# A change to a kernel

A Trainium2 kernel in raw Bass. Each change is traced through the code before it is run; then its result is given, and at the end why.

## The inputs

From the reference program:

~~~python
kernel_name = 'mk_flamingo_gated_d1_seqx_r4_f5b802'
~~~

The reference program's inputs, by name, type and shape:

~~~text
x: float32 [4, 512, 512]
ctx_512: float32 [4, 512, 128]
g_xattn: float32 [1]
g_ffn: float32 [1]
L0_xattn_Wq: float32 [128, 128]
L0_xattn_Wk: float32 [128, 128]
L0_xattn_gamma_raw: float32 []
L0_ffn_gate_w: float32 [8, 512]
L0_ffn_w1: float32 [8, 1024, 512]
L0_ffn_w2: float32 [8, 512, 1024]
L0_ffn_w3: float32 [8, 1024, 512]
~~~

## The kernel

This version passes the check below. Parts that the changes do not touch are left out, as marked.

~~~python
from contextlib import ExitStack
import concourse.bass as bass
from concourse import mybir
F32 = mybir.dt.float32
F32R = mybir.dt.float32r
BF16 = mybir.dt.bfloat16
F16 = mybir.dt.float16
I8 = mybir.dt.int8
I32 = mybir.dt.int32
U32 = mybir.dt.uint32
ALU = mybir.AluOpType
ACT = mybir.ActivationFunctionType
# ... lines 13 to 22 left out
E, I = 8, 1024
DC = D // P
IC = I // P
COLS = 512
# ... lines 27 to 50 left out
PAIR_COLS = 2 * P
WIDE_COLS = PAIR_COLS + P // 2
PAIR_TILES = ((0, P), (P, P))
WIDE_TILES = PAIR_TILES + ((PAIR_COLS, P // 2),)
# ... lines 55 to 57 left out
FIRST, END, PAIR_TURN, WIDE_AT, THIRD_AT, WIDE_TURN, FRESH_AT, WIDE_SO_FAR, WIDE_IN_ALL = range(9)
ENTRIES, ENTRY_ROW = 9, 12
def build(nc, x, xT, ctxT, wq_rows, wk_rows, gateT, weights, gains, out):
# ... lines 61 to 69 left out
    with stack:
# ... lines 71 to 94 left out
        S = front[:, 0:TILES * N].rearrange("p (t n) -> p t n", n=N)
# ... lines 96 to 154 left out
        weighed = rank8[:, :, :].rearrange("p (i k) e -> p i k e", k=2)
        mask = sb("mask", [P, PAIR, E], BF16, part1)
        before = sb("before", [P, 3, E], BF16, part1)
        mask_sum = sb("mask_sum", [P, E], F32, part1)
        region_row = sb("region_row", [P, PAIR, E], F32, part1)
        place_of = weighed
        place_f = sb("place_f", [P, PAIR, 2], F32, part1)
        place_i = sb("place_i", [P, PAIR, 2], I32, part1)
        column_i = sb("column_i", [P, PAIR, 2], I32, part1)
        column = sb("column", [P, 2, PAIR, 2], F32, part1)
        slot = sb("slot", [P, 2, PAIR, 2], F32, part1)
        early_slot = sb("early_slot", [P, PAIR], F32, part1)
        meta = sb("meta", [P, B, TB, ROW - D], F32, part1)
        from_one = sb("from_one", [P, 2 * P], F16, part1)
        columns = sb("columns", [P, PLACES], F16, part1)
        number_h = sb("number_h", [P, TILES], F16, part1)
        number = sb("number", [P, TILES], F32, part1)
        pad_row = sb("pad_row", [P, 3], F32, part1)
        padding = sb("padding", [P, 1], F32, part1)
        least = sb("least", [P, E], F32, part1)
        early_row = sb("early_row", [P, 1], F32, part1)
        blk_i = sb("blk_i", [P, E], I32, part1)
        blk_j = sb("blk_j", [P, E], I32, part1)
        blk_f = sb("blk_f", [P, E], F32, part1)
        blk_1 = sb("blk_1", [P, E], F32, part1)
        part1.close()
        xtile = sb("xtile", [P, ROW])
        xT_hi = sb("xT_hi", [P, DC, P], F32R)
        xT_lo = sb("xT_lo", [P, DC, P], F32R)
        act_g = sb("act_g", [P, 2, COLS])
        h = sb("h", [P, 2, COLS])
        hT_hi = sb("hT_hi", [P, 2, COLS], F32R)
        hT_lo = sb("hT_lo", [P, 2, COLS], F32R)
        y = sb("y", [P, D])
        w_hi.append(sb("w2_hi", [P, OPS, OPW], F32R))
        w2_lo = sb("w2_lo", [P, OPS, OPW], F32R)
        w_lo.append(sb("w1_lo", [P, OPS, OPW], F32R))
        w_lo.append(w2_lo)
        x_body = sb("x_body", [P, 3, ROW])
        y_body = sb("y_body", [P, 2, D])
        xT_body_hi = sb("xT_body_hi", [P, DC, WIDE_COLS], F32R)
        xT_body_lo = sb("xT_body_lo", [P, DC, WIDE_COLS], F32R)
        ctx_sb = work[:, 0:2048].rearrange("p (b n) -> p b n", b=B)
        base_score = wk[:, :].rearrange("p (t e) -> p t e", e=E)
        wqk = scratch[:, 0:P]
        ones = scratch[:, P:2 * P]
        sim_stats = scratch[:, 2 * P:2 * P + 6 * TILES].rearrange("p (b i s) -> p b i s", b=B, s=6)
        pads = scratch[:, 512:512 + 3 * ROW].rearrange("p (j n) -> p j n", j=3)
        pad = pads[:, 0, :]
        xT_in_raw = [raw[:, 1 + k // 2, DC * N * (k % 2):DC * N * (k % 2 + 1)].rearrange("p (c n) -> p c n", c=DC) for k in range(B)]
        QT = [work[:, 2048 + N * k:2048 + N * (k + 1)] for k in range(B)]
        flags = [work[:, 4096 + 256 * k:4352 + 256 * k].bitcast(BF16) for k in range(ON_VECTOR)]
        signs = [work[:, 4864 + 128 * k:4992 + 128 * k].bitcast(I8) for k in range(2 * (HALF - ON_VECTOR))]
        over = [work[:, 4096 + 256 * k:4352 + 256 * k].bitcast(BF16) for k in range(HALF)]
        over += [raw[:, 2, 256 * k:256 * (k + 1)].bitcast(BF16) for k in range(HALF)]
        squares_x = raw[:, 2, TILES * P:TILES * P + TB * N].rearrange("p (i n) -> p i n", n=N)
        left_over = work[:, 4096:4096 + N]
        A_at = [scratch[:, 0:2048], work[:, 2048:4096], work[:, 0:2048], work[:, 2048:4096]]
        A = [at.rearrange("p (i n) -> p i n", i=TB) for at in A_at]
        routing = [scratch, xb[:, 2:4, :, :].rearrange("p b i n -> p (b i n)")]
        SLOTS = PICKS * P // 2
        in_slot = [r[:, 0:SLOTS].bitcast(F16).rearrange("p (m s) -> p m s", s=P) for r in routing]
        in_column = [r[:, SLOTS:SLOTS + PICKS * PLACES // 2].bitcast(F16).rearrange("p (m c) -> p m c", m=PICKS) for r in routing]
        early_hot = [in_slot[k][:, 0:PAIR, :] for k in (0, 0, 1)]
        squares = [scratch[:, 0:TB * N].rearrange("p (i n) -> p i n", n=N), A[2]]
        turned = [scratch[0:E, TB * N + N * k:TB * N + N * (k + 1)] for k in range(2)] + [S[0:E, 3 * TB + k, :] for k in range(2)]
        table_f = scratch[:, SCRATCH - ENTRIES * E:SCRATCH]
        over_half_f, odd_f, wide, over_half, odd = (scratch[:, SCRATCH - (ENTRIES + k) * E:SCRATCH - (ENTRIES + k - 1) * E] for k in range(1, 6))
        over_half, odd = over_half.bitcast(I32), odd.bitcast(I32)
        body_rows = scratch[:, TB * N:TB * N + E * BODY_ROWS]
        row_shift = scratch[:, TB * N + E * BODY_ROWS:TB * N + E * BODY_ROWS + 3 * PLACES].rearrange("p (j c) -> p j c", j=3)
        by_chunk = [[w[:, :, :].rearrange("p k (c w m) -> p k c w m", c=DC, w=2) for w in ws] for ws in (w_hi[0:2], w_lo[0:2])]
        by_rows = [w[:, :, :].rearrange("p k (c n) -> p k c n", c=DC) for w in (*w_hi[0:2], *w_lo[0:2])]
        raw_by_rows = [raw[:, q, :].rearrange("p (k c n) -> p k c n", k=OPS, c=DC) for q in range(2)]
        h_chunk_hi = hT_hi[:, :, :].rearrange("p s n -> p (s n)")
        h_chunk_lo = hT_lo[:, :, :].rearrange("p s n -> p (s n)")
        y_tiles = [y[:, :], y_body[:, 0, :], y_body[:, 1, :]]
        token_i = meta[:, :, :, TOKEN - D].bitcast(I32)
        even = [S[:, TB * k:TB * (k + 1), :] for k in (0, 1, 2, 1)]
        bank = [stack.enter_context(nc.psum_tensor(f"bank{k}", [P, COLS], F32)) for k in range(8)]
# ... lines 235 to 241 stand in the diff
        scores_ps = [bank[k][:, 128:128 + PAIR * E].rearrange("p (i e) -> p i e", e=E) for k in (7, 5)]
        rank_ps = [bank[k][:, 0:PAIR * E].rearrange("p (i e) -> p i e", e=E) for k in (7, 5)]
        early_ps = bank[7][:, PAIR * E:PAIR * E + 1]
        total_ps = bank[5][:, PAIR * E:PAIR * E + E]
        early_row_ps = bank[7][:, 96:98]
        turned_ps = [bank[k][0:E, :] for k in (4, 6, 4, 6)]
        rows_ps = bank[6][:, 0:PLACES]
        wqk_in, gate_in, gain_in_s = sem("wqk_in"), sem("gate_in"), sem("gain_in_s")
        ctx_in = [sem(f"ctx_in{b}") for b in range(B)]
        x_in = [sem(f"x_in{b}") for b in range(B)]
        xT_in = [sem(f"xT_in{b}") for b in range(B)]
        raw_in = [sem(f"raw_in{q}") for q in range(GROUPS)]
        raw_in_0 = [sem(f"raw_in_0_{q}") for q in range(GROUPS)]
        hi_in = [sem(f"hi_in{q}") for q in range(2)]
        consts = sem("consts")
        wqk_mm, wqk_set = sem("wqk_mm"), sem("wqk_set")
        qk_mm, qk_out, sim_mm, sim_out = sem("qk_mm"), sem("qk_out"), sem("sim_mm"), sem("sim_out")
        sim_moments, sd_set = sem("sim_moments"), sem("sd_set")
        probe_set = [sem("probe_set0"), sem("probe_set1")]
        act_counted = [sem("act_counted0"), sem("act_counted1")]
        probe_final, masked_set = sem("probe_final"), sem("masked_set")
        flag_set, sign_set = sem("flag_set"), sem("sign_set")
        top8_set = sem("top8_set")
        settled_set, settled_mm, thr_set = sem("settled_set"), sem("settled_mm"), sem("thr_set")
        gains_act, gains_set = sem("gains_act"), sem("gains_set")
        mean_x_set, spread_x_set, base_set = sem("mean_x_set"), sem("spread_x_set"), sem("base_set")
        ln1_set, ln2_set, third_added, blank_in = sem("ln1_set"), sem("ln2_set"), sem("third_added"), sem("blank_in")
        sig_set, A_set, AA_mm, x1_set = sem("sig_set"), sem("A_set"), sem("AA_mm"), sem("x1_set")
        x1_stored = [sem(f"x1_stored{b}") for b in range(B)]
        x1_found, meta_found = [sem(f"x1_found{b}") for b in range(B)], [sem(f"meta_found{q}") for q in range(2)]
        scores_mm, meta_set = sem("scores_mm"), sem("meta_set")
        turned_mm, turned_out = sem("turned_mm"), sem("turned_out")
        gate_sums, gate_set, base_mm, base_out, even_out = sem("gate_sums"), sem("gate_set"), sem("base_mm"), sem("base_out"), sem("even_out")
        ones_set, mean_set, spread_set = sem("ones_set"), sem("mean_set"), sem("spread_set")
        lead_set, share_set, mask_set, rank_mm = sem("lead_set"), sem("share_set"), sem("mask_set"), sem("rank_mm")
        place_set, slot_set, column_set, rows_mm = sem("place_set"), sem("slot_set"), sem("column_set"), sem("rows_mm")
        early_hot_set, early_row_mm, early_row_set = sem("early_hot_set"), sem("early_row_mm"), sem("early_row_set")
        table_set, pool_step = sem("table_set"), sem("pool_step")
        hi_set = [sem(f"hi_set{q}") for q in range(GROUPS)]
        lo_set = [sem(f"lo_set{q}") for q in range(GROUPS)]
        xtile_free, y_out = sem("xtile_free"), sem("y_out")
        xtile_in, xn_set, xT_mm, xhi_set, xT_set = sem("xtile_in"), sem("xn_set"), sem("xT_mm"), sem("xhi_set"), sem("xT_set")
        gate_mm, piece_done = [sem("gate_mm0"), sem("gate_mm1")], [sem(f"piece_done{q}") for q in range(GROUPS)]
        silu_set, h_set = [sem("silu_set0"), sem("silu_set1")], [sem("h_set0"), sem("h_set1")]
        hT_mm, hhi_set = [sem("hT_mm0"), sem("hT_mm1")], [sem("hhi_set0"), sem("hhi_set1")]
        hT_set = [sem("hT_set0"), sem("hT_set1")]
        y_set, y_added = sem("y_set"), sem("y_added")
        more_pads_in = sem("more_pads_in")
        rows_set, x_body_in, x_body_set = sem("rows_set"), sem("x_body_in"), sem("x_body_set")
        x_body_mm, x_last_mm, x_body_hi, xT_body_set = sem("x_body_mm"), sem("x_last_mm"), sem("x_body_hi"), sem("xT_body_set")
        gate_chunk_mm, up_chunk_mm, y_chunk_mm = sem("gate_chunk_mm"), sem("up_chunk_mm"), sem("y_chunk_mm")
        silu_chunk, h_chunk, h_chunk_high, h_chunk_set = sem("silu_chunk"), sem("h_chunk"), sem("h_chunk_high"), sem("h_chunk_set")
        def entries(eng, e, needed=(FIRST,)):
            _, values = nc.values_load_multi_w_load_instructions(table[0:1, bass.ds(e * ENTRY_ROW, ENTRIES)], engines=[eng.engine], min_val=0, max_val=MOST,
                                                                   skip_runtime_bounds_check_because="tabulate() counts bodies, of which there are fewer than MOST")
            bounded = {FIRST: MOST - 1, WIDE_SO_FAR: E}
            return [nc.s_assert_within(v, 0, bounded[k]) if k in needed else v for k, v in enumerate(values)]
        block = stack.enter_context(nc.Block())
        @block.sync
        def _(sp):
            sp.dma_start(wq[:, :], wq_rows).then_inc(wqk_in, 16)
            sp.dma_start(wk[:, :], wk_rows).then_inc(wqk_in, 16)
            for b in range(B):
                sp.dma_start(ctx_sb[:, b, :], ctxT[:, b, :]).then_inc(ctx_in[b], 16)
            sp.dma_start(gate_w[:, :, :], gateT).then_inc(gate_in, 16)
            for b in range(B):
                sp.dma_start(xT_in_raw[b], xT[b]).then_inc(xT_in[b], 16)
            for b in range(B):
                sp.dma_start(xb[:, b, :, :], x_tiles[b]).then_inc(x_in[b], 16)
            sp.dma_start(raw[:, 0, :], w_groups[0, 0]).then_inc(raw_in_0[0], 16)
            sp.wait_ge(consts, 1)
            sp.dma_start(found[P + PAIR * P:P + TOKENS, :].rearrange("(i p) d -> p i d", p=P),
                         pad.unsqueeze(1).to_broadcast([P, PAIR, ROW])).then_inc(blank_in, 16)
            sp.wait_ge(base_mm, B)
            sp.dma_start(raw[:, 1, :], w_groups[0, 1]).then_inc(raw_in_0[1], 16)
            sp.wait_ge(masked_set, TILES)
            sp.wait_ge(spread_x_set, B)
            sp.dma_start(raw[:, 2, :], w_groups[0, 2]).then_inc(raw_in_0[2], 16)
            def store_x1(b):
                sp.wait_ge(x1_set, TB * (b + 1))
# ... lines 322 to 345 left out
        def _(pool):
# ... lines 347 to 486 left out
            with pool.Fori(0, E) as e:
                of = entries(pool, e)
                wide_at = of[WIDE_AT]
                with pool.Fori(of[FIRST], of[END]) as n:
                    nth = pool.snap(n + 1)
                    gather_body(nth)
                    with pool.If(n == 0):
                        pool.nop()
                    with pool.Else():
                        add_body(n + WRITTEN)
                        with pool.If(n == of[THIRD_AT]):
                            add_tile(2, P // 2, third_added)
                        with pool.Else():
# ... lines 500 to 504 left out
            with pool.If(entries(pool, E - 1, ())[WIDE_AT] < MOST):
                add_tile(2, P // 2, third_added)
            with pool.Else():
# ... lines 508 to 512 left out
        def _(pe):
# ... lines 514 to 628 left out
            def transpose_x(n, into=X_BANK):
                pe.wait_ge(xn_set, n)
                for c in range(DC):
                    last = nc.tensor.transpose(bank[into][:, c * P:(c + 1) * P], xtile[:, c * P:(c + 1) * P], ident[:, :])
                last.then_inc(xT_mm, 1)
            def first_layer(s, which, c):
                into = (GATE if which == 0 else UP)[s]
                last = three(bank[into][:, :].rearrange("p (k m) -> p k m", k=OPS), xT_hi[:, c, :], xT_lo[:, c, :],
                             by_chunk[0][s][:, :, c, which, :], by_chunk[1][s][:, :, c, which, :], c == 0, c == DC - 1)
                if c == DC - 1 and which == 0:
                    last.then_inc(gate_mm[s], 1)
                return last
            def turn_pair(into):
                for c in range(DC):
                    for j in range(2):
                        at = c % 2 * PAIR_COLS + j * P
                        last = nc.tensor.transpose(bank[into[c // 2]][:, at:at + P], x_body[:, j, c * P:(c + 1) * P], ident[:, :])
                last.then_inc(x_body_mm, 1)
            def turn_last():
                half = P // 2
                for c in range(DC):
                    last = nc.tensor.transpose(bank[X_LAST][:, c * half:(c + 1) * half], x_body[0:half, 2, c * P:(c + 1) * P], ident[0:half, 0:half])
                last.then_inc(x_last_mm, 1)
            def transpose_h(s):
                for c in range(DC):
                    last = nc.tensor.transpose(bank[H_BANK[s]][:, c * P:(c + 1) * P], h[:, s, c * P:(c + 1) * P], ident[:, :])
                last.then_inc(hT_mm[s], 1)
            def second_layer(chunks):
                for k in chunks:
                    s, cols = k // DC, slice(k % DC * P, (k % DC + 1) * P)
                    w_cols = slice(k % 2 * COLS, (k % 2 + 1) * COLS)
                    last = three(bank[Y_BANK][:, :], hT_hi[:, s, cols], hT_lo[:, s, cols], w_hi[2][:, k // 2, w_cols],
                                 w_lo[2][:, k // 2, w_cols], k == 0, k == IC - 1)
                return last
            add_transposed(0, range(TB))
            add_transposed(1, range(TB))
            even_scores(0)
            even_scores(1)
            add_transposed(2, range(2))
            turn_scores(0)
            turn_scores(1)
            add_transposed(2, range(2, TB))
            add_transposed(3, range(1))
            ranks(0)
            add_transposed(3, range(1, 3))
            early_blocks(0)
            add_transposed(3, range(3, TB))
            even_scores(2)
            early_blocks(1)
            even_scores(3)
            transpose_x(1, X_FIRST)
            turn_scores(2)
            turn_scores(3)
            for g in range(WRITTEN):
                nth = g + 1
                pe.wait_ge(xT_set, nth)
                for c in range(DC):
                    if g == 0:
                        pe.wait_ge(lo_set[0], c + 1)
                    first_layer(0, 0, c)
                    first_layer(0, 1, c).then_inc(piece_done[0], 1)
                if g == 0:
                    ranks(1)
                for c in range(2):
                    if g == 0:
                        pe.wait_ge(lo_set[1], c + 1)
                    first_layer(1, 0, c)
                    first_layer(1, 1, c).then_inc(piece_done[1], 1)
                if g == 1:
                    all_blocks(0)
                    all_blocks(1)
                for c in range(2, DC):
                    if g == 0:
                        pe.wait_ge(lo_set[1], c + 1)
                    first_layer(1, 0, c)
                if g == 0:
                    early_blocks(2)
                pe.wait_ge(h_set[0], nth)
                transpose_h(0)
                for c in range(2, DC):
                    first_layer(1, 1, c).then_inc(piece_done[1], 1)
                pe.wait_ge(hT_set[0], nth)
                if g == 0:
                    pe.wait_ge(lo_set[2], 1)
                pe.wait_ge(y_out, nth)
                second_layer([0])
                pe.wait_ge(h_set[1], nth)
                if g == 0:
                    pe.wait_ge(place_set, 2)
                transpose_h(1)
                second_layer([1]).then_inc(piece_done[2], 1)
                pe.wait_ge(hT_set[1], nth)
                for k in range(1, OPS):
                    if k == OPS - 1 and g + 1 < WRITTEN:
                        transpose_x(nth + 1)
                    elif k == OPS - 1:
                        pe.wait_ge(x_body_set, 1)
                        turn_pair(X_ENTRY)
                        turn_last()
                    if g == 0:
                        pe.wait_ge(lo_set[2], k + 1)
# ... lines 730 to 736 stand in the diff
                return last
            def y_of(k, tiles):
                at = k % 3 * WIDE_COLS
                w_cols = slice(k % 2 * COLS, (k % 2 + 1) * COLS)
                for j, (first, rows) in enumerate(tiles):
                    cols = slice(at + first, at + first + rows)
                    last = three(bank[Y_BODY[j]][0:rows, :], h_chunk_hi[:, cols], h_chunk_lo[:, cols], w_hi[2][:, k // 2, w_cols],
                                 w_lo[2][:, k // 2, w_cols], k == 0, k == IC - 1)
                last.then_inc(y_chunk_mm, 1)
            pe.wait_ge(table_set, 1)
            with pe.Fori(0, E) as e:
                split = [pe.snap(e * OPS + j + 1) for j in range(OPS)]
                of = entries(pe, e)
                wide_at = of[WIDE_AT]
                with pe.Fori(of[FIRST], of[END]) as n:
                    nth = pe.snap(n + 1)
                    next_nth = pe.snap(n + 2)
                    y_free = pe.snap(n + WRITTEN + 1)
                    chunk = [pe.snap(n * IC + k + 1) for k in range(IC)]
                    def y_chunk(k, tiles):
                        pe.wait_ge(h_chunk_set, chunk[k])
                        pe.wait_ge(lo_set[2], split[k // 2])
                        if k == 0:
                            pe.wait_ge(y_out, y_free)
                        y_of(k, tiles)
                    def body(cols, tiles):
                        pe.wait_ge(xT_body_set, nth)
# ... lines 764 to 774 stand in the diff
                            if k >= 2:
# ... lines 776 to 785 stand in the diff
            act.dma_start(gain_in[:, :], gains.partition_broadcast(P)).then_inc(gain_in_s, 16)
            nc.scalar.preload_act_table(ACT.Sigmoid)
            act.wait_ge(gain_in_s, 16)
            nc.scalar.activation(tanh_x, gain_in[:, 0:1], ACT.Tanh)
            nc.scalar.activation(gamma, gain_in[:, 1:2], ACT.Sigmoid)
            nc.scalar.activation(tanh_f, gain_in[:, 2:3], ACT.Tanh).then_inc(gains_act, 1)
            act.wait_ge(wqk_mm, 1)
            nc.scalar.activation(wqk[:, :], bank[7][:, 0:P], ACT.Copy).then_inc(wqk_set, 1)
            def projected(b):
                act.wait_ge(qk_mm, b + 1)
                nc.scalar.activation(QT[b], bank[4 + b % 2][:, :], ACT.Copy).then_inc(qk_out, 1)
            def similar(b):
                for i in range(TB):
                    act.wait_ge(sim_mm, b * TB + i + 1)
                    nc.scalar.activation(S[:, b * TB + i, :], bank[i][:, :], ACT.Copy).then_inc(sim_out, 1)
            def count(half, k):
                act.wait_ge(probe_set[half], k + 1)
                for n in range(ON_VECTOR, HALF):
                    t = half * HALF + n
                    last = nc.scalar.activation(signs[half * (HALF - ON_VECTOR) + n - ON_VECTOR], S[:, t, :], ACT.Sign,
                                                bias=probe[k % 2][:, t, 0:1], scale=-1.0, accum_out=act_sum[:, t:t + 1])
                last.then_inc(act_counted[half], 1)
            projected(0)
            projected(1)
            similar(0)
            projected(2)
            similar(1)
            projected(3)
            similar(2)
            similar(3)
            count(0, 0)
            for k in range(SEARCH):
                count(1, k)
                if k + 1 < SEARCH:
                    count(0, k + 1)
            def sign_of(t):
                nc.scalar.activation(over[t], S[:, t, :], ACT.Sign, bias=probe[SEARCH % 2][:, t, 0:1], scale=-1.0,
                                     accum_out=act_sum[:, t:t + 1]).then_inc(sign_set, 1)
            def split_high(q, steps):
                for j in steps:
                    nc.scalar.activation(w_hi[q][:, j, :], raw[:, q, j * OPW:(j + 1) * OPW], ACT.Copy).then_inc(hi_set[q], 1)
            def sigmoids(b):
                if b == 0:
                    act.wait_ge(y_added, 16)
                    act.wait_ge(third_added, 16)
                    act.wait_ge(more_pads_in, 16)
                    act.wait_ge(blank_in, 16)
                else:
                    act.wait_ge(masked_set, TILES)
                if b == 3:
                    act.wait_ge(AA_mm, TB * 2)
                nc.scalar.activation(A[b], S[:, b * TB:(b + 1) * TB, :], ACT.Sigmoid, scale=SIM_SCALE).then_inc(sig_set, 1)
            def even_rows(b, tiles=range(TB)):
                if b == 3:
                    act.wait_ge(turned_mm, 2)
                    act.wait_ge(x1_set, 2 * TB)
                for i in tiles:
                    act.wait_ge(AA_mm, TB * b + i + 1)
                    nc.scalar.activation(even[b][:, i, :], bank[i][:, :], ACT.Copy, scale=c2).then_inc(even_out, 1)
            def spreads(b):
                act.wait_ge(mean_set, b + 1)
                if b % 2 == 1:
                    act.wait_ge(spread_set, b)
                for i in range(TB):
                    t = TB * b + i
                    last = nc.scalar.activation(squares[b // 2][:, i, :], xb[:, b, i, :], ACT.Square, bias=minus_mean[:, b, i:i + 1],
                                                scale=1.0, accum_out=spread[:, t:t + 1])
                last.then_inc(spread_set, 1)
            def shares(q):
                act.wait_ge(lead_set, q + 1)
                nc.scalar.activation(share[:, :, :], lead[:, :, :], ACT.Sigmoid).then_inc(share_set, 1)
            def normal_x(n):
                act.wait_ge(xtile_in, n * 16)
                nc.scalar.activation(xtile[:, 0:D], xtile[:, 0:D], ACT.Identity, bias=xtile[:, SHIFT:SHIFT + 1],
                                     scale=xtile[:, SCALE:SCALE + 1]).then_inc(xn_set, 1)
            def x_high(n, of=X_BANK):
                act.wait_ge(xT_mm, n)
                nc.scalar.activation(xT_hi[:, :, :], bank[of][:, :].rearrange("p (c n) -> p c n", c=DC), ACT.Copy).then_inc(xhi_set, 1)
            def spreads_x(b):
                act.wait_ge(x_in[b], 16)
# ... lines 866 to 910 left out
            def silu(s, nth):
                act.wait_ge(gate_mm[s], nth)
                nc.scalar.activation(act_g[:, s, :], bank[GATE[s]][:, :], ACT.Silu).then_inc(silu_set[s], 1)
# ... lines 914 to 934 left out
            def last_high(nth):
                act.wait_ge(x_last_mm, nth)
                nc.scalar.activation(xT_body_hi[:, :, PAIR_COLS:WIDE_COLS], bank[X_LAST][:, 0:DC * P // 2].rearrange("p (c n) -> p c n", c=DC),
# ... lines 938 to 940 left out
            pair_high(0, X_ENTRY)
            pair_high(1, X_ENTRY)
            last_high(1)
            act.wait_ge(table_set, 1)
            with act.Fori(0, E) as e:
                of = entries(act, e)
                arrived = act.snap(e * 16 + 16)
                with act.Fori(of[FIRST], of[END]) as n:
                    nth = act.snap(n + 1)
                    next_nth = act.snap(n + 2)
                    chunk = [act.snap(n * IC + k + 1) for k in range(IC)]
                    def silu_of(k, cols):
                        act.wait_ge(gate_chunk_mm, chunk[k])
                        nc.scalar.activation(act_g[:, k % 2, 0:cols], bank[GATE[k % 2]][:, 0:cols], ACT.Silu).then_inc(silu_chunk, 1)
                    def chunk_high(k, cols):
                        act.wait_ge(h_chunk, chunk[k])
                        nc.scalar.activation(h_chunk_hi[:, k % 3 * WIDE_COLS:k % 3 * WIDE_COLS + cols], h[:, k % 2, 0:cols],
                                             ACT.Copy).then_inc(h_chunk_high, 1)
                    def fresh_high(k):
# ... lines 960 to 962 left out
                        act.wait_ge(up_chunk_mm, chunk[k])
                        split_high(q, [j])
                    def fresh_high_2(j):
                        if j == 0:
                            act.wait_ge(raw_in[2], arrived)
                        act.wait_ge(y_chunk_mm, chunk[2 * j + 1])
                        split_high(2, [j])
                    def body(cols, turn):
                        for k in range(IC - 1):
                            silu_of(k, cols)
                            chunk_high(k, cols)
                            if turn:
                                fresh_high(k)
                            if k == 2:
                                with act.If(n == of[FRESH_AT]):
                                    split_high(1, [OPS - 1])
                                    split_high(2, [2, 3])
                                with act.Else():
                                    act.nop()
                            if turn and k in (4, 6):
                                fresh_high_2(k // 2 - 2)
                            if k == 4:
                                normal_body(nth)
                        silu_of(IC - 1, cols)
                        act.wait_ge(x_body_mm, next_nth)
                        act.wait_ge(up_chunk_mm, chunk[IC - 1])
                        pair_high(0, X_BODY)
                        chunk_high(IC - 1, cols)
                        pair_high(1, X_BODY)
                        last_high(next_nth)
                    with act.If(n == of[PAIR_TURN]):
                        body(PAIR_COLS, True)
                    with act.Else():
                        with act.If(n == of[WIDE_TURN]):
                            body(WIDE_COLS, True)
                        with act.Else():
                            with act.If(n == of[WIDE_AT]):
                                body(WIDE_COLS, False)
                            with act.Else():
                                body(PAIR_COLS, False)
# ... lines 1003 to 1006 left out
        def _(dve):
# ... lines 1008 to 1135 left out
            with dve.If(rows_settled < TOKENS):
# ... lines 1137 to 1149 left out
            with dve.Else():
# ... lines 1151 to 1364 left out
            def last_low(done):
                dve.wait_ge(x_body_hi, done)
                V.tensor_tensor(xT_body_lo[:, :, PAIR_COLS:WIDE_COLS], bank[X_LAST][:, 0:DC * P // 2].rearrange("p (c n) -> p c n", c=DC),
                                xT_body_hi[:, :, PAIR_COLS:WIDE_COLS].bitcast(F32), ALU.subtract).then_inc(xT_body_set, 1)
            def scale_tile(j):
                rows = WIDE_TILES[j][1]
                V.tensor_scalar(y_tiles[j][0:rows, :], bank[Y_BODY[j]][0:rows, :], weight_body[1][0:rows, j:j + 1], None, ALU.mult)
# ... lines 1372 to 1400 left out
            def product(s, nth, ups):
                dve.wait_ge(silu_set[s], nth)
                dve.wait_ge(piece_done[s], ups)
                V.tensor_tensor(h[:, s, :], bank[UP[s]][:, :], act_g[:, s, :], ALU.mult).then_inc(h_set[s], 1)
            def h_low(s, nth):
                dve.wait_ge(hhi_set[s], nth)
                V.tensor_tensor(hT_lo[:, s, :], bank[H_BANK[s]][:, :], hT_hi[:, s, :].bitcast(F32), ALU.subtract).then_inc(hT_set[s], 1)
            def scale_y(e, g, ups):
                dve.wait_ge(piece_done[2], ups)
                dve.wait_ge(y_added, g * 16 + 16)
                V.tensor_scalar(y[:, :], bank[Y_BANK][:, :], meta_now[:, e:e + 1], None, ALU.mult).then_inc(y_out, 1)
                V.tensor_copy(token_out[:, 0:1], token_now[:, :]).then_inc(y_set, 1)
            mask_A(0)
            mask_A(1)
            x1(0)
            mask_A(2)
            x1(1)
            mask_A(3)
            base_scores()
            first_low(0, range(2))
            choose(0)
            leads(0)
            first_low(0, [2])
            places(0)
            early_places()
            early_slots(0)
            weights_of(0)
            early_rows(0)
            early_slots(1)
            slots_and_columns(0)
            x1(2)
            x1(3)
            first_low(0, [3])
            first_low(1, [0])
            x_low(1, X_FIRST)
            take_meta()
            V.memset(small[:, 5:6], 0.0).then_inc(y_out, 1)
            first_low(1, [1])
            pad_early()
            choose(1)
            leads(1)
            first_low(1, range(2, OPS))
            weights_of(1)
            places(1)
            early_places()
            early_slots(2)
            product(0, 1, OPS)
            early_rows(1)
            split_low(2, 0, [0])
            h_low(0, 1)
            product(1, 1, OPS)
            slots_and_columns(1)
            split_low(2, 0, [1])
            h_low(1, 1)
            split_low(2, 0, range(2, OPS))
            x_low(2)
            slots(0)
            scale_y(0, 0, OPS)
            take_meta()
            slots(1)
            product(0, 2, 2 * OPS)
            order_rows()
            place_rows([0])
            next_rows(0)
            h_low(0, 2)
            product(1, 2, 2 * OPS)
            h_low(1, 2)
            tabulate()
            place_rows([1])
            pair_low(0, 1, X_ENTRY)
            pair_low(1, 2, X_ENTRY)
            last_low(3)
            scale_y(0, 1, 2 * OPS)
            place_rows(range(2, E))
            with dve.Fori(0, E) as e:
                of = entries(dve, e, (FIRST, WIDE_SO_FAR))
                thirds_before = dve.snap(of[WIDE_SO_FAR] * 16)
                thirds = dve.snap(of[WIDE_SO_FAR] * 16 + 16)
                after = dve.snap(e + 1)
                before_e = dve.snap(e - 1)
                with dve.Fori(of[FIRST], of[END]) as n:
                    chunk = [dve.snap(n * IC + k + 1) for k in range(IC)]
                    x_highs = [dve.snap(n * 3 + k + 4) for k in range(3)]
                    done_before = dve.snap(n * IC)
                    added_before = dve.snap(n * 32 + 16)
                    nth = dve.snap(n + 1)
# ... lines 1487 to 1493 stand in the diff
                        V.tensor_tensor(h_chunk_lo[:, at], h[:, k % 2, 0:cols], h_chunk_hi[:, at].bitcast(F32),
                                        ALU.subtract).then_inc(h_chunk_set, 1)
                    def body(cols, turn):
                        take_body(e)
                        next_rows(nth)
                        for k in range(IC - 1):
                            chunk_product(k, cols)
                            if k == 0:
                                with dve.If(n == 0):
                                    dve.nop()
                                with dve.Else():
                                    scale_body(done_before, added_before)
                                    with dve.If(n == of[THIRD_AT]):
                                        scale_third(thirds_before)
                                    with dve.Else():
                                        no_third(thirds)
                                    pass_tokens()
                                keep_body()
                            chunk_low(k, cols)
                            if turn:
                                split_low(k // OPS, e, [k % OPS])
                            if k == 2:
                                with dve.If(n == of[FRESH_AT]):
                                    split_low(1, before_e, [OPS - 1])
                                    split_low(2, e, [2, 3])
                                with dve.Else():
                                    dve.nop()
                            if turn and k in (4, 6):
                                split_low(2, after, [k // 2 - 2])
                        chunk_product(IC - 1, cols)
                        pair_low(0, x_highs[0], X_BODY)
                        chunk_low(IC - 1, cols)
                        pair_low(1, x_highs[1], X_BODY)
                        last_low(x_highs[2])
                    with dve.If(n == of[PAIR_TURN]):
                        body(PAIR_COLS, True)
                    with dve.Else():
                        with dve.If(n == of[WIDE_TURN]):
                            body(WIDE_COLS, True)
                        with dve.Else():
                            with dve.If(n == of[WIDE_AT]):
                                body(WIDE_COLS, False)
                            with dve.Else():
                                body(PAIR_COLS, False)
                            dve.nop()
                        dve.nop()
                    dve.nop()
            end = dve.value_load(table[0:1, (E - 1) * ENTRY_ROW + END:(E - 1) * ENTRY_ROW + END + 1], min_val=1, max_val=MOST)
            of = entries(dve, E - 1, (WIDE_SO_FAR,))
            scale_body(end * IC, end * 32 + 16)
            with dve.If(of[WIDE_AT] < MOST):
                scale_third(of[WIDE_SO_FAR] * 16 + 16)
            with dve.Else():
                no_third(of[WIDE_SO_FAR] * 16 + 16)
            pass_tokens()
def kernel(x, ctx_512, g_xattn, g_ffn, L0_xattn_Wq, L0_xattn_Wk, L0_xattn_gamma_raw, L0_ffn_gate_w,
           L0_ffn_w1, L0_ffn_w2, L0_ffn_w3):
    import numpy as np
    import concourse.bacc as bacc
    from concourse.bass_utils import run_bass_kernel_spmd
    def plain(a):
        return np.ascontiguousarray(np.asarray(a))
    w1, w2, w3 = (plain(a) for a in (L0_ffn_w1, L0_ffn_w2, L0_ffn_w3))
    first = np.stack([w1, w3], axis=0).reshape(2, E, 2, OPS, P, DC, P).transpose(1, 6, 2, 3, 5, 0, 4)
    second = w2.reshape(E, D, IC, P).transpose(0, 3, 2, 1)
    arrays = {
        "x": plain(x).reshape(TOKENS, D),
        "xT": plain(plain(x).reshape(B, N, DC, P).transpose(0, 3, 2, 1)),
        "ctxT": plain(plain(ctx_512).transpose(2, 0, 1)),
        "wq_rows": plain(L0_xattn_Wq),
        "wk_rows": plain(L0_xattn_Wk),
        "gateT": plain(plain(L0_ffn_gate_w).T.reshape(DC, P, E).transpose(1, 0, 2)),
        "weights": plain(np.concatenate([first.reshape(E, P, -1), second.reshape(E, P, -1)], axis=2)),
        "gains": plain(np.concatenate([plain(a).reshape(-1) for a in (g_xattn, L0_xattn_gamma_raw, g_ffn)])),
    }
    nc = bacc.Bacc("TRN2", target_bir_lowering=False, num_devices=1)
    aps = [nc.dram_tensor(k, a.shape, mybir.dt.from_np(a.dtype), kind="ExternalInput").ap() for k, a in arrays.items()]
    out = nc.dram_tensor("out", (TOKENS + 3 * P, D), F32, kind="ExternalOutput").ap()
    build(nc, *aps, out)
    result = run_bass_kernel_spmd(nc, [arrays], core_ids=[0])
    return result.results[0]["out"][0:TOKENS].reshape(B, N, D)
~~~

## The check

Each version is built for the chip and then run in the instruction-level simulator with its race detector on. The run must end, and the outputs must be finite and agree with the reference within bounds. A version can fail by a data race, a semaphore race, a deadlock, NaN or inf, wrong values, a read of memory that it has not written, or a refusal by the build. The simulator fills memory that was never written with NaN and refuses most reads of bytes that still belong to an earlier tile.

## Change 1, to the kernel above

~~~diff
--- before.py
+++ after.py
@@ -235,7 +235,7 @@
         GATE, UP, Y_BANK, X_BANK = (0, 2), (1, 3), 7, 6
         H_BANK = (4, 5)
         X_FIRST = 0
-        UP_BODY, Y_BODY, X_BODY, X_ENTRY, X_LAST = 1, (4, 5, 3), (6, 7), (6, 3), 0
+        UP_BODY, Y_BODY, X_BODY, X_ENTRY, X_LAST = (1, 6, 1, 6, 1, 6, 1, 1), (4, 5, 3), (6, 7), (6, 3), 0
         base_ps = bank[7][:, 256:256 + TILES * (E + 1)].rearrange("p (t e) -> p t e", e=E + 1)
         gate_ps = bank[6][:, 64:64 + E]
         settled_ps = bank[6][0:1, 64:65]
@@ -730,7 +730,7 @@
                     second_layer([2 * k, 2 * k + 1]).then_inc(piece_done[2], 1)
             def up_or_gate(k, which, cols):
                 s, j = k // OPS, k % OPS
-                into = bank[UP_BODY] if which else bank[GATE[k % 2]]
+                into = bank[UP_BODY[k]] if which else bank[GATE[k % 2]]
                 for c in range(DC):
                     last = three(into[:, 0:cols], by_chunk[0][s][:, j, c, which, :], by_chunk[1][s][:, j, c, which, :],
                                  xT_body_hi[:, c, 0:cols], xT_body_lo[:, c, 0:cols], c == 0, c == DC - 1)
@@ -764,11 +764,12 @@
                         for k in range(IC):
                             pe.wait_ge(lo_set[k // OPS], split[k % OPS])
                             up_or_gate(k, 0, cols).then_inc(gate_chunk_mm, 1)
-                            if k > 0:
-                                pe.wait_ge(h_chunk, chunk[k - 1])
+                            if k >= 2:
+                                pe.wait_ge(h_chunk, chunk[k - 2] if k < IC - 1 else chunk[k - 1])
                             up_or_gate(k, 1, cols).then_inc(up_chunk_mm, 1)
                             if k == 6:
                                 pe.wait_ge(x_body_set, next_nth)
+                                pe.wait_ge(h_chunk, chunk[k - 1])
                                 turn_pair(X_BODY)
                             if k == IC - 1:
                                 turn_last()
@@ -776,10 +777,10 @@
                                 y_chunk(k - 2, tiles)
                         y_chunk(IC - 2, tiles)
                         y_chunk(IC - 1, tiles)
-                    with pe.If(n != wide_at):
+                    with pe.If(n == wide_at):
+                        body(WIDE_COLS, WIDE_TILES)
+                    with pe.Else():
                         body(PAIR_COLS, PAIR_TILES)
-                    with pe.Else():
-                        body(WIDE_COLS, WIDE_TILES)
                     pe.nop()
         @block.scalar
         def _(act):
@@ -1487,7 +1488,7 @@
                     def chunk_product(k, cols):
                         dve.wait_ge(silu_chunk, chunk[k])
                         dve.wait_ge(up_chunk_mm, chunk[k])
-                        V.tensor_tensor(h[:, k % 2, 0:cols], bank[UP_BODY][:, 0:cols], act_g[:, k % 2, 0:cols], ALU.mult).then_inc(h_chunk, 1)
+                        V.tensor_tensor(h[:, k % 2, 0:cols], bank[UP_BODY[k]][:, 0:cols], act_g[:, k % 2, 0:cols], ALU.mult).then_inc(h_chunk, 1)
                     def chunk_low(k, cols):
                         at = slice(k % 3 * WIDE_COLS, k % 3 * WIDE_COLS + cols)
                         dve.wait_ge(h_chunk_high, chunk[k])
~~~

### Trace

1. Hunks in order.
   - `UP_BODY` goes from bank 1 to the tuple (1, 6, 1, 6, 1, 6, 1, 1).
   - `up_or_gate` indexes it with k. The gate halves still use `GATE[k % 2]`, banks 0 and 2.
   - In the PE body, the wait before the up matmuls moves from `k > 0`, `chunk[k - 1]` to `k >= 2`, `chunk[k - 2]`, except that k=7 keeps `chunk[6]`. A wait for `chunk[5]` is added before `turn_pair(X_BODY)`.
   - The PE If/Else is inverted, with its bodies swapped.
   - `chunk_product` on DVE reads `bank[UP_BODY[k]]`.

2. Up banks inside one body. With n=0, `chunk[k]` is k+1, and product k raises `h_chunk` to it. Up(2) reuses bank 1 and waits for 1, so product 0 has read it. Up(3) reuses bank 6 and waits for 2. Up(5) waits for 4 and up(6) waits for 5, again the earlier user of the same bank. Up(7) reuses bank 1 directly after up(6) and waits for 7, which is `chunk[6]`. Each reuse has its own reader's count.

3. Does the transpose at k=6 hit bank 6 while product 5 reads it? `turn_pair(X_BODY)` writes banks 6 and 7. The added `pe.wait_ge(h_chunk, chunk[k - 1])` waits for `chunk[5]`, the last product from bank 6. Product 6 reads bank 1. No conflict there.

4. Up(1) has no `h_chunk` wait and writes bank 6, which the turned x of the next body occupied. Its readers are `pair_high` on ACT and `pair_low` on DVE. The body opens with `pe.wait_ge(xT_body_set, nth)`. `last_low` raises that semaphore, comes after both `pair_low` calls on DVE, and waits for the highs through `x_body_hi`. The Trainium skill calls the VectorE queue strict FIFO. The body of `pair_low` is left out; nothing printed contradicts this. For n=0 the entry transposes use (6, 3) and `last_low(3)` closes them likewise.

5. Up(0) writes bank 1 after product 7 of the previous body. The PE's last `y_chunk(IC - 1, tiles)` waited for `h_chunk_set` at chunk 7. That follows `h_chunk_high`, which follows `h_chunk`, so product 7 had finished.

6. The removed wait also had a second job: what protects the gate banks? Gate(k) writes `bank[GATE[k % 2]]`, and `silu_of(k - 2)` on ACT reads it.
   - Before the change, up(k-1) waited for `chunk[k - 2]`. Product k-2 waits for `silu_chunk` at that value, so that silu had finished before gate(k) was issued.
   - Now trace n=0. k=0: `lo_set[0]`, gate(0) to bank 0, up(0) to bank 1, no `h_chunk` wait. k=1: `lo_set[0]`, gate(1) to bank 2, up(1) to bank 6, again no wait. k=2: `lo_set[0]` at `split[2]`, then gate(2) to bank 0. The first `h_chunk` wait comes only after gate(2).

7. Can `lo_set[0]` order it? That count comes from weight splitting of an earlier body or the prologue (`first_low(0, ...)`), not from this body's silu(0). `xT_body_set` at nth also precedes this body. `up_or_gate` is printed in full apart from the helper `three`, which takes only operands and flags. So silu(0) reading bank 0 and gate(2) writing it have no order.

8. A middle trip: gate(3) overwrites bank 2, read by silu(1). By then the PE has waited for `chunk[0]` at up(2) and for `h_chunk_set` at `chunk[0]` in `y_chunk(0, tiles)`. Those prove silu(0), not silu(1). Gate(6) is the same: the latest proof is product 3, while silu(4) reads bank 0. For k=7, up(6) and y_chunk(4) prove product 4; the added k=6 wait for `chunk[5]` proves silu(5), so gate(7) alone is safe. `turn_last` into bank 0 follows up(7)'s wait for `chunk[6]`, so silu(6) is done.

9. Remaining places. `h_chunk_hi` has three slots; up(k) is still issued after `y_chunk(k-3)`, so slot reuse is ordered. `act_g` is protected because ACT's `chunk_high(k-1)` waits on product k-1 before silu(k+1). The swapped If/Else picks the same body for each n. No circular wait appears: each new wait asks for an older product than the one it replaced.

10. Weighing: the up banks are well fenced, but gate(2) to gate(6) lose the transitive wait on the silu that reads their bank. The Trainium skill says TensorE and ScalarE on one bank and quadrant must be kept apart by semaphore. In usual timing silu(0) may well finish during gate(1) and up(1), so values could come out right, yet no semaphore orders the pair. The forecast is a data race on PSUM bank 0 between gate(2) and silu(0), in the first body.

Verdict before the run: it fails with a data race (chance of passing: 7 in 100).

### Result

The version failed with a data race.

~~~text
PsumBankConflict: PSUM bank conflict (core 0): PE WRITE(bank0) and the earlier Activation READ(bank0) both use PSUM bank 0, partitions 0-31, and nothing orders them: the earlier instruction is Activation instruction #154 and engine PE is only synchronized with Activation instructions through #153.
Prior Instruction I-2143 : ACT Activation wait:S[gate_chunk_mm]>=R[Activation_tmp_2140] out=[dt.float32@act_g_set:[[1024, 128], [1, 256]]] in=[dt.float32@bank0_set:[[512, 128], [1, 256]], 0, 1, 0] func=ActivationFunctionType.Silu  update:S[silu_chunk]++1
Current Instruction I-1579 :  PE Matmult wait:S[lo_set0]>=R[PE_tmp_1576] out=[dt.float32@bank0_set:[[512, 128], [1, 256]]] in=[dt.float32r@xT_body_hi_set:[[1280, 128], [1, 256]], dt.float32r@w0_hi_set+2048:[[4096, 128], [1, 128]]] start_tensor_calc=True stop_tensor_calc=False tile_size=(128, 128) tile_position=(0, 0) 
~~~

## Trying a fix

Step 6 found this. PE's bank0 WRITE, I-1579, waiting only on lo_set0, is gate(2); Activation #154, I-2143, is silu(0), while PE is synchronized through #153. Each gate(k) from k=2 must await `silu_chunk` at `chunk[k - 2]`, which also covers step 8's trips.

~~~diff
--- before.py
+++ after.py
@@ -764,4 +764,6 @@
                         for k in range(IC):
                             pe.wait_ge(lo_set[k // OPS], split[k % OPS])
+                            if k >= 2:
+                                pe.wait_ge(silu_chunk, chunk[k - 2])
                             up_or_gate(k, 0, cols).then_inc(gate_chunk_mm, 1)
                             if k >= 2:
~~~

Every reused gate bank now waits for its own reader, at the count that silu raises on ACT in order. The kernel before the change already ordered each of these silus ahead of the same gate, through product k-2, so no new circular wait arises. The two up banks keep their fences. The remaining risk is a left-out use of bank 6 that up(1) meets; the message stopped at bank 0. A pass is likely. Chance of passing: 88 in 100.

The patched version passed the check.

The run confirms the forecast: with the `silu_chunk` waits no conflict is reported, though the patched version was not run on a chip. The patch cures the fault and keeps the alternating up banks. "Each gate(k) from k=2 must await" is too wide: gate(7) already follows product 5 through the k=6 wait, as step 8 says, so its new wait adds no order. The waits for gate(3) to gate(6) were not tested alone.

## Why change 1 failed

Before the change, one wait on `h_chunk` served two banks: it freed the up bank directly and, through `silu_chunk`, the gate bank. The deciding rule is the check's own: two engines' accesses to one PSUM bank and quadrant (the message names bank 0, partitions 0-31) need an order. The Trainium skill says that TensorE writes overlapping ScalarE reads of one bank and quadrant raise `PSUM_COLLISION`, and the colliding reader mostly gets wrong data; that overlap was not run.

The trace in hindsight. Steps 6 and 7 decided it. Step 8's recount holds: gate(2) to gate(6) lose their order, and gate(7) keeps it. The run of the failing version shows only the first of these.

Step 9 is false in "each new wait asks for an older product than the one it replaced": up(7) keeps `chunk[6]`, and the added k=6 wait asks for `chunk[5]`, the same product that up(6) waited for before the change. Neither is newer than before, so the absence of a cycle stands.

Step 4 rested partly on the left-out `pair_low`; the patched version keeps that bank 6 scheme and passes the check.

To carry over. When a semaphore wait is relaxed, for instance because one buffer gained a second bank, list every other bank or buffer whose reuse that wait ordered through its chain (here the gate banks, through product and silu), and recheck each against the new count.
